# A change to a kernel

A Trainium2 kernel in raw Bass. Each change is traced through the code before it is run; then its result is given, and at the end why.

## The inputs

From the reference program:

~~~python
kernel_name = 'mk_xattn_seq_d4_seqx_r4_974c2d'
~~~

The reference program's inputs, by name, type and shape:

~~~text
x: float32 [4, 1024, 256]
ctx_1024: float32 [4, 77, 256]
mask_1x1xSxS_bk0: bool [1, 1, 1024, 1024]
L0_xattn_sa_wq: float32 [256, 256]
L0_xattn_sa_bq: float32 [256]
L0_xattn_sa_wk: float32 [256, 256]
L0_xattn_sa_bk: float32 [256]
L0_xattn_sa_wv: float32 [256, 256]
L0_xattn_sa_bv: float32 [256]
L0_xattn_sa_wo: float32 [256, 256]
L0_xattn_sa_bo: float32 [256]
L0_xattn_ca_wq: float32 [256, 256]
L0_xattn_ca_bq: float32 [256]
L0_xattn_ca_wk: float32 [256, 256]
L0_xattn_ca_bk: float32 [256]
L0_xattn_ca_wv: float32 [256, 256]
L0_xattn_ca_bv: float32 [256]
L0_xattn_ca_wo: float32 [256, 256]
L0_xattn_ca_bo: float32 [256]
L0_xattn_ff_w1: float32 [256, 1024]
L0_xattn_ff_b1: float32 [1024]
L0_xattn_ff_w2: float32 [1024, 256]
L0_xattn_ff_b2: float32 [256]
L0_xattn_ln1_g: float32 [256]
L0_xattn_ln1_b: float32 [256]
L0_xattn_ln2_g: float32 [256]
L0_xattn_ln2_b: float32 [256]
L0_xattn_ln3_g: float32 [256]
L0_xattn_ln3_b: float32 [256]
L1_xattn_Wq: float32 [3, 256, 256]
L1_xattn_bq: float32 [3, 256]
L1_xattn_Wk: float32 [3, 256, 256]
L1_xattn_bk: float32 [3, 256]
L1_xattn_Wv: float32 [3, 256, 256]
L1_xattn_bv: float32 [3, 256]
L1_xattn_gamma: float32 [3, 256]
L1_xattn_beta: float32 [3, 256]
L1_xattn_Wff: float32 [3, 256, 256]
L1_xattn_bff: float32 [3, 256]
L2_xattn_Wq: float32 [256, 256]
L2_xattn_bq: float32 [256]
L2_xattn_Wk: float32 [256, 256]
L2_xattn_bk: float32 [256]
L2_xattn_Wv: float32 [256, 256]
L2_xattn_bv: float32 [256]
L2_xattn_Wo: float32 [256, 256]
L2_xattn_bo: float32 [256]
L2_xattn_gamma: float32 [256]
L2_xattn_beta: float32 [256]
L3_xattn_Wq: float32 [256, 256]
L3_xattn_bq: float32 [256]
L3_xattn_Wk: float32 [256, 256]
L3_xattn_bk: float32 [256]
L3_xattn_Wv: float32 [256, 256]
L3_xattn_bv: float32 [256]
L3_xattn_ln_gamma: float32 [256]
L3_xattn_ln_beta: float32 [256]
~~~

## The kernel

This version passes the check below. Parts that the changes do not touch are left out, as marked.

~~~python
from contextlib import ExitStack
import concourse.bass as bass
from concourse import mybir
F32 = mybir.dt.float32
F32R = mybir.dt.float32r
BF16 = mybir.dt.bfloat16
U8 = mybir.dt.uint8
I32 = mybir.dt.int32
ALU = mybir.AluOpType
ACT = mybir.ActivationFunctionType
AX = mybir.AxisListType
P = 128
B, T, D = 4, 1024, 256
C = 77
TILES = T // P
HALF = 512
FH = D // P
FF = 4 * D
BIG = 1e30
LOWEST = -1e29
NEG = -4294967295.0
PAD = 64
RING = [0, 1, 2, 3, 6]
KM, ACC, DEN = 0, 6, 7
QM_RING = {16: [4, 5, 7], 64: [4, 5]}
SETS = 3
LEAD = {16: 5, 64: 3}
PAIR = {16: 2, 64: 1}
STACK_DMAS = {16: 4, 64: 4}
PBUFS = 6
class Attention:
    def __init__(self, number, dh, own, relu, masked, scale):
        self.number, self.dh, self.own, self.relu, self.masked, self.scale = number, dh, own, relu, masked, scale
        self.keyed = relu
        self.heads = D // dh
ATTENTIONS = [Attention(0, 16, True, False, True, 0.25), Attention(1, 16, False, False, False, 0.25),
# ... lines 37 to 39 left out
UNIT = FH * D
PHASE_UNITS = [4, 4, 8, 4, 4, 4, 4, 3]
PHASE_AT = [sum(PHASE_UNITS[:i]) * UNIT for i in range(8)]
ROWS = 4
LN_COL = [0, 2, 4]
FF_COL = 6
QK_COL = 10
VECTORS = QK_COL + 2 * len(ATTENTIONS)
class Counts:
    def __init__(self):
        self.job = self.act = self.dve = self.kq = 0
        self.slot = self.exp = self.turn = 0
        self.qm = self.m = self.placed = 0
        self.joined = self.keys = 0
        self.pv = self.acc = 0
        self.ln = self.xn = self.x = self.xb = 0
        self.bd = self.ms = self.pads = self.sums = 0
        self.stacked = (0,) * SETS
        self.phase = 0
class Step:
    def __init__(self, n, kind, a=None, by=None, bank=0, reuse=None, free=None, first=False, last=False,
                 g=0, c=0, hl=0, half=0, pair=0, head=0, t=0, tile=0, f=0, side="", source="", scaled=None,
                 part=0, row=0, into="", eps=None, own=False, buf=0, units=None):
        self.kind, self.a, self.by, self.bank, self.reuse, self.free = kind, a, by, bank, reuse, free
        self.first, self.last, self.g, self.c, self.hl, self.half, self.pair = first, last, g, c, hl, half, pair
        self.head, self.t, self.tile, self.f, self.side, self.source, self.scaled = head, t, tile, f, side, source, scaled
        self.part, self.row, self.into, self.eps, self.own, self.buf, self.units = part, row, into, eps, own, buf, units
        self.job, self.act, self.dve, self.kq, self.slot, self.exp = n.job, n.act, n.dve, n.kq, n.slot, n.exp
        self.turn, self.qm, self.m, self.placed, self.pv, self.acc = n.turn, n.qm, n.m, n.placed, n.pv, n.acc
        self.ln, self.xn, self.x, self.xb, self.bd, self.ms = n.ln, n.xn, n.x, n.xb, n.bd, n.ms
        self.pads, self.sums, self.stacked, self.phase, self.joined, self.keys = n.pads, n.sums, n.stacked, n.phase, n.joined, n.keys
        self.pv_before = 0
def schedule():
# ... lines 73 to 76 left out
    def put(kind, **place):
        steps.append(Step(n, kind, **place))
    def job(kind, by, **kw):
        n.job += 1
        n.act += by == "act"
        n.dve += by in ("dve", "both")
        n.kq += by == "both"
        jobs[n.job] = (n.act, n.dve)
        put(kind, by=by, bank=RING[(n.job - 1) % len(RING)], reuse=jobs.get(n.job - len(RING), (0, 0)), **kw)
    def turn_in(source, scaled=None, xn=0):
        for half in range(2):
            for f in range(FH):
                job("to_features", "act", source=source, scaled=scaled, half=half, f=f)
    def norm(kind, eps):
        n.ln += 1
        put("norm", into=kind, eps=eps)
        n.xn += TILES * (kind == "features")
        n.x += TILES * (kind == "x")
    def take_slot():
        n.slot += 1
        return slots.get(n.slot - 2, (0, 0))
    def attend(a):
        if not a.own:
            prepare_context(a)
        put("begin_attention", a=a)
        if a.own:
            n.pads += 1
            put("pads", a=a)
        if not a.relu and a.number < 6:
            n.xb += 1
            put("bias_x", row=1)
        if a.own:
            self_attention(a)
        elif a.dh == 16:
            cross_attention_16(a)
        else:
            cross_attention_64(a)
        put("end_attention", a=a)
    def km(a, **kw):
        free = take_slot()
        n.exp += 1
        slots[n.slot] = (n.exp, n.turn)
        put("km", a=a, free=free, buf=(n.exp - 1) % PBUFS, **kw)
    def pv(a, last, units, **kw):
        n.pv += 1
        n.acc += last
        for u in units:
            pv_of_exp[u] = n.pv
        put("pv", a=a, last=last, units=units, **kw)
    def turn(a, **kw):
        if a.own or a.dh == 64:
            free = take_slot()
            n.turn += 1
            slots[n.slot] = (n.exp, n.turn)
            put("turn", a=a, free=(*free, 0), bank=KM + 2 * ((n.slot - 1) % 2), **kw)
        else:
            used, place = take_qm_bank(a)
            n.turn += 1
            used.append((0, 0, n.turn))
            put("turn", a=a, **place, **kw)
    def take_qm_bank(a):
        if a not in qm_banks:
            qm_banks.clear()
            qm_banks[a] = []
        used, ring = qm_banks[a], QM_RING[a.dh]
        return used, dict(bank=ring[len(used) % len(ring)],
                          free=used[-len(ring)] if len(used) >= len(ring) else (0, 0, 0))
    def qm(a, **kw):
        used, place = take_qm_bank(a)
        n.qm += 1
        used.append((n.qm, 0, 0))
        put("qm", a=a, **place, **kw)
    def m(a, **kw):
        used, place = take_qm_bank(a)
        n.m += 1
        used.append((0, n.m, 0))
        put("m", a=a, **place, **kw)
        if a.own:
            n.placed += 16 * PAIR[a.dh]
    qm_banks = {}
    def stack(a, g):
        dmas = 16 * PAIR[a.dh] * (STACK_DMAS[a.dh] if a.own else 2)
        n.stacked = tuple(c + dmas * (i == g % SETS) for i, c in enumerate(n.stacked))
        put("stack", a=a, g=g)
    pv_of_exp = {}
    def kq(a, side, f, half):
        job("project_kq", "both", a=a, side=side, f=f, half=half)
    def v(a, t):
        job("project_v", "dve", a=a, t=t)
    def self_attention(a):
        per = PAIR[a.dh]
        groups = a.heads // per
        units = TILES * per
        for half in range(2):
            kq(a, "k", 0, half)
        for half in range(2):
# ... lines 173 to 176 left out
        exp0 = n.exp
        maxima = iter([(g, i) for g in range(groups) for i in range(units)])
        def take_maxima(tiles=1):
            for _ in range(tiles):
                g, i = next(maxima, (0, None))
                if i is not None:
                    for half in range(2):
                        qm(a, g=g, tile=i, half=half)
                    if i == units - 1:
                        n.joined += 1
                        put("join", a=a, g=g)
# ... lines 188 to 217 left out
        turn(a, g=groups - 1)
    def prepare_context(a):
        n.pads += 1
        put("pads", a=a)
        for f in range(FH):
            kq(a, "k", f, 0)
        v(a, 0)
        n.bd += 1
        put("spread_keys", a=a)
        if a.dh == 16:
            n.keys += 16 * 2 * a.heads
            put("stack_keys", a=a)
# ... lines 230 to 237 left out
        def rows(g):
            n.stacked = tuple(c + 32 * (i == g % SETS) for i, c in enumerate(n.stacked))
            put("rows", a=a, g=g)
# ... lines 241 to 265 left out
        turn(a, g=groups - 2)
        pv(a, True, [n.exp - 1, n.exp], g=groups - 1, c=0)
        turn(a, g=groups - 1)
    def cross_attention_64(a):
# ... lines 270 to 278 left out
        m(a, half=0)
# ... lines 280 to 282 left out
        for half in range(2):
            for g in range(a.heads // group):
# ... lines 285 to 292 left out
                pv(a, True, units, half=half, g=g)
# ... lines 294 to 297 left out
        turn(a, **pending)
    def phase(number):
        n.phase = number
        put("phase")
    def next_phase():
        put("phase_end")
    put("load")
    job("to_features_ctx", "act")
    for p in range(2):
        phase(p)
        norm("features", 1e-5)
        turn_in("xn", LN_COL[p])
        attend(ATTENTIONS[p])
        turn_in("attended")
        for t in range(TILES):
            job("add_projected", "dve", t=t)
        next_phase()
    phase(2)
    norm("features", 1e-5)
    turn_in("xn", LN_COL[2])
# ... lines 318 to 320 left out
        for half in range(2):
            job("hidden", "act", f=f, half=half)
    for t in range(TILES):
        job("add_hidden", "dve", t=t)
    next_phase()
    for p in range(3, 6):
        phase(p)
        n.sums += 1
        put("sums", own=p > 3)
        if p > 3:
            job("key_row", "act", part=0)
            job("key_row", "act", part=1)
        turn_in("x")
        attend(ATTENTIONS[p - 1])
        n.x += 1
        put("add_attended")
        norm("x", None)
        turn_in("x")
        for t in range(TILES):
            job("leaky", "dve", t=t)
        next_phase()
    phase(6)
    turn_in("x")
    attend(ATTENTIONS[5])
    turn_in("attended")
    for t in range(TILES):
        job("add_projected", "dve", t=t)
    norm("x", 1e-5)
    next_phase()
    phase(7)
    turn_in("x")
    attend(ATTENTIONS[6])
    n.x += 1
    put("add_attended")
    norm("x", 1e-6)
    next_phase()
    put("store")
# ... lines 358 to 361 left out
def attention_stack(nc, x, ctx_in, mask, mask_t, weights, rows, vectors, out):
# ... lines 363 to 367 left out
    with ctx:
        def sb(name, shape, dt=F32):
            return ctx.enter_context(nc.sbuf_tensor(name, shape, dt))
        def sem(name):
            cleared_each_batch.append(ctx.enter_context(nc.semaphore(name)))
            return cleared_each_batch[-1]
        cleared_each_batch = []
        X = sb("X", [P, TILES, D])
        XN = sb("XN", [P, TILES, D])
        HT = sb("HT", [P, FH, T])
        QK = sb("QK", [P, 4, FH, T], F32R)
        VP = sb("VP", [P, 4096 + PBUFS * T])
        STACK = sb("STACK", [P, 4 * SETS, T], F32R)
        MASK_Q = sb("MASK_Q", [P, TILES, T], BF16)
        MASK_K = sb("MASK_K", [P, TILES, T], BF16)
        W = [sb("W_even", [P, 8 * UNIT]), sb("W_odd", [P, 4 * UNIT])]
        R = [sb("R_even", [P, ROWS, D]), sb("R_odd", [P, ROWS, D])]
        KEY_ROW = sb("KEY_ROW", [P, T], BF16)
        CT = sb("CT", [P, FH, C])
        COL = sb("COL", [P, FH, VECTORS])
        ACCS = sb("ACCS", [P, 2, HALF])
        CX = ACCS[0:C, 0, 0:D]
        TMP = sb("TMP", [P, HALF])
        VEC = TMP[0:VECTORS, 0:D]
# ... lines 392 to 397 left out
        half_power = sb("half_power", [P, 2, TILES])
        stats = sb("stats", [P, TILES, 6])
        mv = sb("mv", [P, TILES, 2])
        var = sb("var", [P, TILES])
        rstd = sb("rstd", [P, TILES])
        M = sb("M", [P, 2, 2, 16])
        MJ = sb("MJ", [P, 2, 16])
        MC = sb("MC", [P, P])
        MT = sb("MT", [P, 2, P], F32R)
        MTC = TMP[:, 0:P]
        REC = sb("REC", [P, 16])
        SUM = sb("SUM", [P, 16])
        rowsum = sb("rowsum", [P, TILES])
# ... lines 411 to 418 left out
        PS = ctx.enter_context(nc.psum_tensor("PS", [P, 8, HALF], F32))
        V = VP[:, 0:4096]
        V16 = V.rearrange("p (c h e) -> p c h e", h=16, e=32)
        V64 = VP[:, 0:TILES * D].rearrange("p (c n) -> p c n", c=TILES)
        PR = VP[:, 4096:4096 + PBUFS * T].rearrange("p (u n) -> p u n", u=PBUFS)
        HID = VP[:, 0:FF // P * T].rearrange("p (f n) -> p f n", f=FF // P)
        WORDS = VP[:, 0:2 * TILES * T // 4].bitcast(I32).rearrange("p (a t n) -> p a t n", a=2, t=TILES)
        RAW = VP[:, 0:2 * TILES * T // 4].bitcast(U8).rearrange("p (a t n) -> p a t n", a=2, t=TILES)
        def spread(a, i, f):
            if a.dh == 16:
                return STACK[:, 4 + 2 * f, 0:8 * C].rearrange("p (h k) -> p h k", h=8)
            return KBD[:, i, f, 0:2, :]
        def stacked_keys(head):
            return STACK[:, 2 * (head // 8), head % 8 * C:(head % 8 + 1) * C]
        KBD = STACK[:, 0:4, :].rearrange("p a n -> p (a n)")[:, 0:4 * 8 * C].rearrange(
            "p (a f h k) -> p a f h k", a=2, f=FH, h=8)
        MS = STACK[:, 4, :].rearrange("p (a n) -> p a n", a=2)
        OF_HEAD = STACK[:, 5, 0:4 * C].rearrange("p (h k) -> p h k", h=4)
        DUMP = TMP[:, :].bitcast(BF16)
        loaded = sem("loaded")
        weights_in = [sem("weights_even"), sem("weights_odd")]
        job_filled = sem("job_filled")
        act_emptied = sem("act_emptied")
        dve_emptied = sem("dve_emptied")
        hi_written = sem("hi_written")
        xn_ready = sem("xn_ready")
        x_ready = sem("x_ready")
        var_ready = sem("var_ready")
        rstd_ready = sem("rstd_ready")
# ... lines 448 to 462 left out
        attended = sem("attended")
# ... lines 464 to 470 left out
        pool_chain = sem("pool_chain")
        stored = sem("stored")
        constants = ctx.enter_context(nc.semaphore("constants"))
        set_up = ctx.enter_context(nc.semaphore("set_up"))
        masks_in = ctx.enter_context(nc.semaphore("masks_in"))
        vectors_in = ctx.enter_context(nc.semaphore("vectors_in"))
        vectors_turned = ctx.enter_context(nc.semaphore("vectors_turned"))
        ended = ctx.enter_context(nc.semaphore("ended"))
        cleared = ctx.enter_context(nc.semaphore("cleared"))
        CONSTANTS = 1
        block = ctx.enter_context(nc.Block())
        def w(s, unit, k, lo, hi):
            base = unit * UNIT + k * D
            return W[s.phase % 2][:, base + lo:base + hi]
        def copy_of(s, group):
            return group % 2 if s.a.dh == 16 else 0
        def wait_weights(engine, s):
            engine.wait_ge(weights_in[s.phase % 2], 32 * (s.phase // 2 + 1))
        def r(s, row, parts=P):
            return R[s.phase % 2][0:parts, row, :]
        @block.sync
        def _(sp):
# ... lines 493 to 495 left out
            with nc.sync.Fori(0, B) as b:
                def load_weights(phase):
                    lo, size = PHASE_AT[phase], PHASE_UNITS[phase] * UNIT
                    sp.dma_start(W[phase % 2][:, 0:size], weights[:, lo:lo + size])\
                        .then_inc(weights_in[phase % 2], 16)
                    sp.dma_start(R[phase % 2][:, :, :], rows[phase:phase + 1].to_broadcast([P, ROWS, D]))\
                        .then_inc(weights_in[phase % 2], 16)
                for s in steps:
                    if s.kind == "phase_end" and s.phase + 2 < 8:
                        sp.wait_ge(phase_done, s.phase + 1)
                        load_weights(s.phase + 2)
                    elif s.kind == "load":
                        sp.dma_start(X[:, :, :], x[b].rearrange("(t p) d -> p t d", p=P)).then_inc(loaded, 16)
                        sp.dma_start(CX[:, :], ctx_in[b]).then_inc(loaded, 16)
                        load_weights(0)
                        load_weights(1)
# ... lines 512 to 567 left out
                    elif s.kind == "store":
                        sp.wait_ge(x_ready, s.x)
                        sp.dma_start(out[b].rearrange("(t p) d -> p t d", p=P), X[:, :, :]).then_inc(stored, 16)
                sp.wait_ge(stored, 16)
                sp.wait_ge(ended, 4 * b + 4)
                sp.sem_inc(stored, 1)
                for semaphore in cleared_each_batch:
                    sp.sem_clear(semaphore)
                sp.sem_inc(cleared, 1)
        @block.gpsimd
        def _(pool):
            made = [0]
            def then(ins):
                made[0] += 1
                ins.then_inc(set_up, 1)
                pool.wait_ge(set_up, made[0])
# ... lines 584 to 599 left out
            for t in range(8):
                then(nc.gpsimd.affine_select(out=of_head[:, :], in_=of_head[:, :], compare_op=ALU.not_equal,
                                             fill=1.0, base=-16 * t, pattern=[[-1, 16]], channel_multiplier=1))
            nc.gpsimd.drain().then_inc(constants, 1)
            with nc.gpsimd.Fori(0, B) as b:
                links = [0]
                def link(ins):
                    links[0] += 1
                    ins.then_inc(pool_chain, 1)
                    pool.wait_ge(pool_chain, links[0])
                for s in steps:
                    if s.kind == "norm":
                        pool.wait_ge(var_ready, s.ln)
                        nc.gpsimd.tensor_tensor(rstd[:, :], var[:, :], half_power[:, 1 if s.eps is None else 0, :],
                                                ALU.pow).then_inc(rstd_ready, 1)
                        pool.wait_ge(rstd_ready, s.ln)
                    elif s.kind == "bias_x":
                        pool.wait_ge(xn_ready, s.xn)
                        pool.wait_ge(job_filled, s.job)
                        wait_weights(pool, s)
                        nc.gpsimd.tensor_tensor(
                            X[:, :, :], X[:, :, :], R[s.phase % 2][:, s.row:s.row + 1, :].to_broadcast([P, TILES, D]),
                            ALU.add).then_inc(x_biased, 1)
                        pool.wait_ge(x_biased, s.xb)
                    elif s.kind == "pads":
                        pool.wait_ge(job_filled, s.job)
# ... lines 626 to 657 left out
        def _(pe):
# ... lines 659 to 666 left out
            with nc.tensor.Fori(0, B) as b:
                for s in steps:
# ... lines 669 to 689 left out
                    elif k == "to_features":
                        source = X if s.source == "x" else XN
                        for i in range(4):
                            t = 4 * s.half + i
                            if s.source == "xn":
                                pe.wait_ge(xn_ready, s.xn - TILES + t + 1)
                            elif i == 0 and s.source == "x":
                                pe.wait_ge(dve_emptied, s.dve)
                                if s.x:
                                    pe.wait_ge(x_ready, s.x)
                            last = nc.tensor.transpose(bank[:, i * P:(i + 1) * P], source[:, t, s.f * P:(s.f + 1) * P],
                                                       ident[:, :])
                        last.then_inc(job_filled, 1)
                    elif k == "key_row":
                        pe.wait_ge(diag_done, 4 * (2 * (s.phase - 4) + s.part + 1))
                        for i in range(4):
                            last = nc.tensor.matmul(bank[:, i * P:(i + 1) * P], ones[:, :], diag[:, i, :],
# ... lines 707 to 922 left out
        def _(act):
# ... lines 924 to 927 left out
            with nc.scalar.Fori(0, B) as b:
                for s in steps:
# ... lines 930 to 954 left out
                    elif k == "hidden":
# ... lines 956 to 986 left out
        def _(dve):
# ... lines 988 to 992 left out
            with nc.vector.Fori(0, B) as b:
                chain = [0]
                def link(ins):
                    chain[0] += 1
                    ins.then_inc(dve_chain, 1)
                def settle():
                    dve.wait_ge(dve_chain, chain[0])
                for s in steps:
# ... lines 1001 to 1016 left out
                    elif k == "sums":
                        dve.wait_ge(dve_emptied, s.dve)
                        link(nc.vector.tensor_reduce(rowsum[:, :], X[:, :, :], AX.X, ALU.add))
                        settle()
                        link(nc.vector.tensor_scalar(qmask[:, :], rowsum[:, :], 0.0, None, ALU.not_equal))
                        link(nc.vector.tensor_scalar(kneg[:, :], rowsum[:, :], 0.0, NEG, ALU.is_equal, ALU.mult))
                        settle()
                        nc.vector.tensor_scalar(kneg_raw[:, :], kneg[:, :], 8.0, None, ALU.mult).then_inc(sums_done, 1)
                        dve.wait_ge(sums_done, s.sums)
                    elif k == "key_row":
                        if s.part == 1:
                            dve.wait_ge(job_filled, s.job - 1)
                        for i in range(4):
                            t = 4 * s.part + i
                            nc.vector.tensor_scalar(diag[:, i, :], ident[:, :], kneg_raw[:, t:t + 1], None,
                                                    ALU.mult).then_inc(diag_done, 1)
                    elif k == "norm":
                        settle()
                        dve.wait_ge(dve_emptied, s.dve) if s.dve else None
                        for t in range(TILES):
                            link(nc.vector.bn_stats(stats[:, t, :], X[:, t, :]))
                        settle()
                        for t in range(TILES):
                            link(nc.vector.bn_aggr(mv[:, t, :], stats[:, t, :]))
                        settle()
                        if s.eps is None:
                            nc.vector.tensor_scalar(var[:, :], mv[:, :, 1], D / (D - 1.0), None,
                                                    ALU.mult).then_inc(var_ready, 1)
                        else:
                            nc.vector.tensor_scalar(var[:, :], mv[:, :, 1], s.eps, None, ALU.add).then_inc(var_ready, 1)
                        dve.wait_ge(rstd_ready, s.ln)
                        scale = rstd
                        if s.eps is None:
                            link(nc.vector.tensor_scalar(var[:, :], rstd[:, :], 1e-8, None, ALU.add))
                            settle()
                            link(nc.vector.reciprocal(SUM[:, 0:TILES], var[:, :]))
                            settle()
                            scale = SUM
                        if s.into == "features":
                            dve.wait_ge(job_filled, s.job)
                            for t in range(TILES):
                                nc.vector.tensor_scalar(XN[:, t, :], X[:, t, :], mv[:, t, 0:1], scale[:, t:t + 1],
                                                        ALU.subtract, ALU.mult).then_inc(xn_ready, 1)
                        else:
                            gamma = 1 if s.phase in (3, 4, 5, 7) else 2
                            for t in range(TILES):
                                link(nc.vector.scalar_tensor_tensor(
                                    out=XN[:, t, :], in0=X[:, t, :], scalar=mv[:, t, 0:1], in1=r(s, gamma),
                                    op0=ALU.subtract, op1=ALU.mult))
                            settle()
                            for t in range(TILES):
                                nc.vector.scalar_tensor_tensor(
                                    out=X[:, t, :], in0=XN[:, t, :], scalar=scale[:, t:t + 1], in1=r(s, gamma + 1),
                                    op0=ALU.mult, op1=ALU.add).then_inc(x_ready, 1)
                            dve.wait_ge(x_ready, s.x)
# ... lines 1072 to 1140 left out
                    elif k == "m":
# ... lines 1142 to 1152 left out
                        else:
# ... lines 1154 to 1156 left out
                            nc.vector.tensor_tensor(
                                MS[:, s.half, :].rearrange("p (t n) -> p t n", t=4),
                                MTC[:, :].rearrange("p (o n) -> p o n", o=1).to_broadcast([P, 4, P]),
                                block16[:, 4 * s.half:4 * s.half + 4].rearrange("p (t o) -> p t o", o=1)
                                .to_broadcast([P, 4, P]), ALU.mult).then_inc(m_spread, 1)
                            dve.wait_ge(m_spread, s.ms)
                    elif k == "turn":
                        dve.wait_ge(turned, s.turn)
                        if s.turn > 1:
                            dve.wait_ge(attended, s.turn - 1)
                        bank = s.bank
                        if s.a.dh == 16:
# ... lines 1169 to 1172 left out
                            for hl in range(2):
                                head = 2 * s.g + hl
                                for half in range(2):
                                    j = 2 * hl + half
                                    last = nc.vector.tensor_tensor(
                                        XN[:, 4 * half:4 * half + 4, 16 * head:16 * head + 16], vals[:, :, j, 0:16],
                                        rec[:, :, j, :].to_broadcast([P, 4, 16]), ALU.mult)
                            last.then_inc(attended, 1)
                        else:
                            vals = PS[:, bank, :].rearrange("p (k j e) -> p k j e", k=4, j=2)
# ... lines 1183 to 1202 left out
                            for j in range(2):
# ... lines 1204 to 1208 left out
                                last = nc.vector.tensor_tensor(
                                    dst, vals[:, :, j, :], to[:, :, j:j + 1].to_broadcast([P, 4, 64]), ALU.mult)
                            last.then_inc(attended, 1)
                    elif k == "end_attention":
                        dve.wait_ge(attended, s.turn)
                    elif k == "add_attended":
                        nc.vector.tensor_tensor(X[:, :, :], X[:, :, :], XN[:, :, :], ALU.add).then_inc(x_ready, 1)
                        dve.wait_ge(x_ready, s.x)
                    elif k in ("add_projected", "add_hidden"):
                        if s.t == 0:
                            dve.wait_ge(x_biased, s.xb)
                        nc.vector.tensor_tensor(X[:, s.t, :], bank[:, 0:D], X[:, s.t, :], ALU.add)\
                            .then_inc(dve_emptied, 1)
                    elif k == "leaky":
                        link(nc.vector.tensor_tensor(TMP[:, 0:D], bank[:, 0:D], r(s, 3), ALU.add))
# ... lines 1224 to 1235 left out
def kernel(**inputs):
# ... lines 1237 to 1239 left out
    def get(name):
        return np.asarray(inputs[name])
    def matrix(a):
        k = a.shape[0] // P
        return a.reshape(k, P, a.shape[1]).transpose(1, 0, 2).reshape(P, -1)
    l0, l1, l2, l3 = (f"L{i}_xattn_" for i in range(4))
# ... lines 1246 to 1257 left out
    vectors = [get(l0 + n) for n in ("ln1_g", "ln1_b", "ln2_g", "ln2_b", "ln3_g", "ln3_b")]
# ... lines 1259 to 1262 left out
    vectors = np.stack(vectors)
# ... lines 1264 to 1269 left out
    args = [nc.dram_tensor(n, a.shape, mybir.dt.from_np(a.dtype), kind="ExternalInput").ap() for n, a in arrays.items()]
    args.append(nc.dram_tensor("out", (B, T, D), F32, kind="ExternalOutput").ap())
# ... lines 1272 to 1275 left out
~~~

## The check

Each version is built for the chip and then run in the instruction-level simulator with its race detector on. The run must end, and the outputs must be finite and agree with the reference within bounds. A version can fail by a data race, a semaphore race, a deadlock, NaN or inf, wrong values, a read of memory that it has not written, or a refusal by the build. The simulator fills memory that was never written with NaN and refuses most reads of bytes that still belong to an earlier tile.

## Change 1, to the kernel above

~~~diff
--- before.py
+++ after.py
@@ -44,12 +44,15 @@
 LN_COL = [0, 2, 4]
 FF_COL = 6
 QK_COL = 10
-VECTORS = QK_COL + 2 * len(ATTENTIONS)
+NORM_COL = {3: QK_COL + 2 * len(ATTENTIONS)}
+NORM_COL.update({p: NORM_COL[3] + 2 * (p - 3) for p in (4, 5, 6)})
+VECTORS = NORM_COL[6] + 2
 class Counts:
     def __init__(self):
         self.job = self.act = self.dve = self.kq = 0
         self.slot = self.exp = self.turn = 0
         self.qm = self.m = self.placed = 0
+        self.rowsums = self.scaled = self.scaled_pool = 0
         self.joined = self.keys = 0
         self.pv = self.acc = 0
         self.ln = self.xn = self.x = self.xb = 0
@@ -59,15 +62,16 @@
 class Step:
     def __init__(self, n, kind, a=None, by=None, bank=0, reuse=None, free=None, first=False, last=False,
                  g=0, c=0, hl=0, half=0, pair=0, head=0, t=0, tile=0, f=0, side="", source="", scaled=None,
-                 part=0, row=0, into="", eps=None, own=False, buf=0, units=None):
+                 part=0, row=0, after=0, eps=None, own=False, buf=0, units=None):
         self.kind, self.a, self.by, self.bank, self.reuse, self.free = kind, a, by, bank, reuse, free
         self.first, self.last, self.g, self.c, self.hl, self.half, self.pair = first, last, g, c, hl, half, pair
         self.head, self.t, self.tile, self.f, self.side, self.source, self.scaled = head, t, tile, f, side, source, scaled
-        self.part, self.row, self.into, self.eps, self.own, self.buf, self.units = part, row, into, eps, own, buf, units
+        self.part, self.row, self.after, self.eps, self.own, self.buf, self.units = part, row, after, eps, own, buf, units
         self.job, self.act, self.dve, self.kq, self.slot, self.exp = n.job, n.act, n.dve, n.kq, n.slot, n.exp
         self.turn, self.qm, self.m, self.placed, self.pv, self.acc = n.turn, n.qm, n.m, n.placed, n.pv, n.acc
         self.ln, self.xn, self.x, self.xb, self.bd, self.ms = n.ln, n.xn, n.x, n.xb, n.bd, n.ms
         self.pads, self.sums, self.stacked, self.phase, self.joined, self.keys = n.pads, n.sums, n.stacked, n.phase, n.joined, n.keys
+        self.rowsums, self.scaled, self.scaled_pool = n.rowsums, n.scaled, n.scaled_pool
         self.pv_before = 0
 def schedule():
     steps = []
@@ -83,25 +87,43 @@
         n.kq += by == "both"
         jobs[n.job] = (n.act, n.dve)
         put(kind, by=by, bank=RING[(n.job - 1) % len(RING)], reuse=jobs.get(n.job - len(RING), (0, 0)), **kw)
-    def turn_in(source, scaled=None, xn=0):
-        for half in range(2):
-            for f in range(FH):
-                job("to_features", "act", source=source, scaled=scaled, half=half, f=f)
-    def norm(kind, eps):
+    def turn_in(source, half, scaled=None, after=0):
+        for f in range(FH):
+            job("to_features", "act", source=source, scaled=scaled, half=half, f=f, after=after)
+    def stats(half, eps):
         n.ln += 1
-        put("norm", into=kind, eps=eps)
-        n.xn += TILES * (kind == "features")
-        n.x += TILES * (kind == "x")
+        rstd_at[half] = n.ln
+        put("stats", half=half, eps=eps)
+    def normalise(half, eps):
+        n.xn += 4
+        put("normalise", half=half, eps=eps, after=rstd_at[half])
+        xn_at[half] = n.xn
+    def scale_x(half, side, row):
+        if side == "pool":
+            n.scaled_pool += 1
+        else:
+            n.scaled += 1
+        put("scale_x", half=half, side=side, row=row)
+    def add_tiles(kind, eps=None):
+        for t in range(TILES):
+            job(kind, "dve", t=t)
+            dve_at[t] = n.dve
+            if kind != "add_projected" and n.phase < 5:
+                n.rowsums += 1
+                put("rowsum", t=t, after=n.dve)
+            if eps is not None and t == 4:
+                stats(0, eps)
+            if eps is not None and t == 6:
+                normalise(0, eps)
+        if eps is not None:
+            stats(1, eps)
+            normalise(1, eps)
+    rstd_at, xn_at, dve_at = {}, {}, {}
     def take_slot():
         n.slot += 1
         return slots.get(n.slot - 2, (0, 0))
     def attend(a):
-        if not a.own:
-            prepare_context(a)
         put("begin_attention", a=a)
-        if a.own:
-            n.pads += 1
-            put("pads", a=a)
         if not a.relu and a.number < 6:
             n.xb += 1
             put("bias_x", row=1)
@@ -174,6 +196,9 @@
         for g in range(SETS):
             if g * per * a.dh < P:
                 stack(a, g)
+        if a.keyed:
+            for part in range(2):
+                job("key_row", "act", part=part)
         exp0 = n.exp
         maxima = iter([(g, i) for g in range(groups) for i in range(units)])
         def take_maxima(tiles=1):
@@ -217,8 +242,6 @@
         pv(a, True, [n.exp - k for k in range(per)][::-1], g=groups - 1, c=TILES - 1)
         turn(a, g=groups - 1)
     def prepare_context(a):
-        n.pads += 1
-        put("pads", a=a)
         for f in range(FH):
             kq(a, "k", f, 0)
         v(a, 0)
@@ -290,6 +313,8 @@
                         qm(a, tile=t, f=f)
                 if pending:
                     turn(a, **pending)
+                    if half == 1 and g == 0:
+                        stats(0, None)
                 pv(a, True, units, half=half, g=g)
                 pending = dict(half=half, g=g)
             if half == 0:
@@ -301,60 +326,83 @@
         put("phase")
     def next_phase():
         put("phase_end")
+    def prepare(number, a):
+        n.pads += 1
+        put("pads", a=a)
+        if not a.own:
+            here = n.phase
+            phase(number)
+            prepare_context(a)
+            n.phase = here
     put("load")
     job("to_features_ctx", "act")
+    phase(0)
+    prepare(0, ATTENTIONS[0])
+    for half in range(2):
+        stats(half, 1e-5)
+    for half in range(2):
+        normalise(half, 1e-5)
     for p in range(2):
-        phase(p)
-        norm("features", 1e-5)
-        turn_in("xn", LN_COL[p])
+        for half in range(2):
+            turn_in("xn", half, LN_COL[p], xn_at[half])
         attend(ATTENTIONS[p])
-        turn_in("attended")
-        for t in range(TILES):
-            job("add_projected", "dve", t=t)
+        if p == 0:
+            prepare(1, ATTENTIONS[1])
+        for half in range(2):
+            turn_in("attended", half)
+        add_tiles("add_projected", eps=1e-5)
         next_phase()
-    phase(2)
-    norm("features", 1e-5)
-    turn_in("xn", LN_COL[2])
+        phase(p + 1)
+    for half in range(2):
+        turn_in("xn", half, LN_COL[2], xn_at[half])
     n.xb += 1
     put("bias_x", row=0)
     for f in range(FF // P):
         for half in range(2):
             job("hidden", "act", f=f, half=half)
-    for t in range(TILES):
-        job("add_hidden", "dve", t=t)
+    add_tiles("add_hidden")
     next_phase()
+    prepare(3, ATTENTIONS[2])
     for p in range(3, 6):
         phase(p)
+        for half in range(2):
+            turn_in("x", half, after=dve_at[4 * half + 3])
         n.sums += 1
         put("sums", own=p > 3)
-        if p > 3:
-            job("key_row", "act", part=0)
-            job("key_row", "act", part=1)
-        turn_in("x")
         attend(ATTENTIONS[p - 1])
-        n.x += 1
-        put("add_attended")
-        norm("x", None)
-        turn_in("x")
-        for t in range(TILES):
-            job("leaky", "dve", t=t)
+        prepare(p + 1, ATTENTIONS[p])
+        for half in range(1 if p == 3 else 0, 2):
+            stats(half, None)
+        for half in range(2):
+            normalise(half, None)
+        for half in range(2):
+            turn_in("xn", half, NORM_COL[p], xn_at[half])
+        scale_x(0, "dve", row=1)
+        scale_x(1, "pool", row=1)
+        add_tiles("leaky")
         next_phase()
     phase(6)
-    turn_in("x")
+    for half in range(2):
+        turn_in("x", half, after=dve_at[4 * half + 3])
     attend(ATTENTIONS[5])
-    turn_in("attended")
-    for t in range(TILES):
-        job("add_projected", "dve", t=t)
-    norm("x", 1e-5)
+    prepare(7, ATTENTIONS[6])
+    for half in range(2):
+        turn_in("attended", half)
+    add_tiles("add_projected", eps=1e-5)
+    for half in range(2):
+        turn_in("xn", half, NORM_COL[6], xn_at[half])
+    scale_x(0, "dve", row=2)
+    scale_x(1, "pool", row=2)
     next_phase()
     phase(7)
-    turn_in("x")
     attend(ATTENTIONS[6])
-    n.x += 1
-    put("add_attended")
-    norm("x", 1e-6)
+    for half in range(2):
+        stats(half, 1e-6)
+    for half in range(2):
+        normalise(half, 1e-6)
+        scale_x(half, "dve", row=1)
+        put("store", half=half)
     next_phase()
-    put("store")
     for s in steps:
         if s.kind == "km":
             s.pv_before = pv_of_exp.get(s.exp - PBUFS, 0)
@@ -442,7 +490,9 @@
         dve_emptied = sem("dve_emptied")
         hi_written = sem("hi_written")
         xn_ready = sem("xn_ready")
-        x_ready = sem("x_ready")
+        rowsummed = sem("rowsummed")
+        x_scaled = sem("x_scaled")
+        x_scaled_pool = sem("x_scaled_pool")
         var_ready = sem("var_ready")
         rstd_ready = sem("rstd_ready")
         x_biased = sem("x_biased")
@@ -503,6 +553,8 @@
                 for s in steps:
                     if s.kind == "phase_end" and s.phase + 2 < 8:
                         sp.wait_ge(phase_done, s.phase + 1)
+                        if s.scaled_pool:
+                            sp.wait_ge(x_scaled_pool, s.scaled_pool)
                         load_weights(s.phase + 2)
                     elif s.kind == "load":
                         sp.dma_start(X[:, :, :], x[b].rearrange("(t p) d -> p t d", p=P)).then_inc(loaded, 16)
@@ -566,9 +618,10 @@
                             sp.dma_start(row.bitcast(F32), MT[hl * TILES:(hl + 1) * TILES, s.m % 2, :].bitcast(F32))\
                                 .then_inc(m_placed, 16)
                     elif s.kind == "store":
-                        sp.wait_ge(x_ready, s.x)
-                        sp.dma_start(out[b].rearrange("(t p) d -> p t d", p=P), X[:, :, :]).then_inc(stored, 16)
-                sp.wait_ge(stored, 16)
+                        sp.wait_ge(x_scaled, s.scaled)
+                        sp.dma_start(out[b].rearrange("(t p) d -> p t d", p=P)[:, 4 * s.half:4 * s.half + 4, :],
+                                     X[:, 4 * s.half:4 * s.half + 4, :]).then_inc(stored, 16)
+                sp.wait_ge(stored, 32)
                 sp.wait_ge(ended, 4 * b + 4)
                 sp.sem_inc(stored, 1)
                 for semaphore in cleared_each_batch:
@@ -601,6 +654,7 @@
                 then(nc.gpsimd.affine_select(out=of_head[:, :], in_=of_head[:, :], compare_op=ALU.not_equal,
                                              fill=1.0, base=-16 * t, pattern=[[-1, 16]], channel_multiplier=1))
             nc.gpsimd.drain().then_inc(constants, 1)
+            pool.wait_ge(masks_in, 33)
             with nc.gpsimd.Fori(0, B) as b:
                 links = [0]
                 def link(ins):
@@ -608,11 +662,22 @@
                     ins.then_inc(pool_chain, 1)
                     pool.wait_ge(pool_chain, links[0])
                 for s in steps:
-                    if s.kind == "norm":
+                    if s.kind == "stats":
                         pool.wait_ge(var_ready, s.ln)
-                        nc.gpsimd.tensor_tensor(rstd[:, :], var[:, :], half_power[:, 1 if s.eps is None else 0, :],
+                        tiles = slice(4 * s.half, 4 * s.half + 4)
+                        nc.gpsimd.tensor_tensor(rstd[:, tiles], var[:, tiles],
+                                                half_power[:, 1 if s.eps is None else 0, tiles],
                                                 ALU.pow).then_inc(rstd_ready, 1)
                         pool.wait_ge(rstd_ready, s.ln)
+                    elif s.kind == "scale_x" and s.side == "pool":
+                        pool.wait_ge(xn_ready, s.xn)
+                        tiles = slice(4 * s.half, 4 * s.half + 4)
+                        gamma, beta = (R[s.phase % 2][:, row:row + 1, :].to_broadcast([P, 4, D])
+                                       for row in (s.row, s.row + 1))
+                        link(nc.gpsimd.tensor_tensor(X[:, tiles, :], XN[:, tiles, :], gamma, ALU.mult))
+                        nc.gpsimd.tensor_tensor(X[:, tiles, :], X[:, tiles, :], beta, ALU.add)\
+                            .then_inc(x_scaled_pool, 1)
+                        pool.wait_ge(x_scaled_pool, s.scaled_pool)
                     elif s.kind == "bias_x":
                         pool.wait_ge(xn_ready, s.xn)
                         pool.wait_ge(job_filled, s.job)
@@ -622,6 +687,8 @@
                             ALU.add).then_inc(x_biased, 1)
                         pool.wait_ge(x_biased, s.xb)
                     elif s.kind == "pads":
+                        if s.turn:
+                            pool.wait_ge(attended, s.turn)
                         pool.wait_ge(job_filled, s.job)
                         if s.a.dh == 16:
                             for plane in range(4 * SETS):
@@ -692,11 +759,9 @@
                         for i in range(4):
                             t = 4 * s.half + i
                             if s.source == "xn":
-                                pe.wait_ge(xn_ready, s.xn - TILES + t + 1)
+                                pe.wait_ge(xn_ready, s.after - 3 + i)
                             elif i == 0 and s.source == "x":
-                                pe.wait_ge(dve_emptied, s.dve)
-                                if s.x:
-                                    pe.wait_ge(x_ready, s.x)
+                                pe.wait_ge(dve_emptied, s.after)
                             last = nc.tensor.transpose(bank[:, i * P:(i + 1) * P], source[:, t, s.f * P:(s.f + 1) * P],
                                                        ident[:, :])
                         last.then_inc(job_filled, 1)
@@ -952,6 +1017,12 @@
                         nc.scalar.activation(QK[:, part, s.f, s.half * HALF:s.half * HALF + n], bank[:, 0:n],
                                              ACT.Relu if s.a.relu else ACT.Identity,
                                              bias=COL[:, s.f, col:col + 1]).then_inc(hi_written, 1)
+                    elif k == "rowsum":
+                        act.wait_ge(dve_emptied, s.after)
+                        if s.t > 1:
+                            act.wait_ge(rowsummed, s.rowsums - 2)
+                        nc.scalar.activation(ACCS[:, s.t % 2, 0:D], X[:, s.t, :], ACT.Copy,
+                                             accum_out=rowsum[:, s.t:s.t + 1]).then_inc(rowsummed, 1)
                     elif k == "hidden":
                         col = FF_COL + s.f // 2
                         nc.scalar.activation(HID[:, s.f, s.half * HALF:(s.half + 1) * HALF], bank, ACT.Relu,
@@ -1015,9 +1086,7 @@
                             link(nc.vector.tensor_scalar(cdiag[:, i, :], ident[0:C, 0:C], cneg_raw[:, 0:1], None,
                                                          ALU.mult))
                     elif k == "sums":
-                        dve.wait_ge(dve_emptied, s.dve)
-                        link(nc.vector.tensor_reduce(rowsum[:, :], X[:, :, :], AX.X, ALU.add))
-                        settle()
+                        dve.wait_ge(rowsummed, s.rowsums)
                         link(nc.vector.tensor_scalar(qmask[:, :], rowsum[:, :], 0.0, None, ALU.not_equal))
                         link(nc.vector.tensor_scalar(kneg[:, :], rowsum[:, :], 0.0, NEG, ALU.is_equal, ALU.mult))
                         settle()
@@ -1030,45 +1099,46 @@
                             t = 4 * s.part + i
                             nc.vector.tensor_scalar(diag[:, i, :], ident[:, :], kneg_raw[:, t:t + 1], None,
                                                     ALU.mult).then_inc(diag_done, 1)
-                    elif k == "norm":
+                    elif k == "stats":
                         settle()
-                        dve.wait_ge(dve_emptied, s.dve) if s.dve else None
-                        for t in range(TILES):
+                        if s.dve:
+                            dve.wait_ge(dve_emptied, s.dve)
+                        tiles = range(4 * s.half, 4 * s.half + 4)
+                        for t in tiles:
                             link(nc.vector.bn_stats(stats[:, t, :], X[:, t, :]))
                         settle()
-                        for t in range(TILES):
+                        for t in tiles:
                             link(nc.vector.bn_aggr(mv[:, t, :], stats[:, t, :]))
                         settle()
+                        tiles = slice(4 * s.half, 4 * s.half + 4)
                         if s.eps is None:
-                            nc.vector.tensor_scalar(var[:, :], mv[:, :, 1], D / (D - 1.0), None,
+                            nc.vector.tensor_scalar(var[:, tiles], mv[:, tiles, 1], D / (D - 1.0), None,
                                                     ALU.mult).then_inc(var_ready, 1)
                         else:
-                            nc.vector.tensor_scalar(var[:, :], mv[:, :, 1], s.eps, None, ALU.add).then_inc(var_ready, 1)
-                        dve.wait_ge(rstd_ready, s.ln)
+                            nc.vector.tensor_scalar(var[:, tiles], mv[:, tiles, 1], s.eps, None,
+                                                    ALU.add).then_inc(var_ready, 1)
+                    elif k == "normalise":
+                        dve.wait_ge(rstd_ready, s.after)
+                        tiles = slice(4 * s.half, 4 * s.half + 4)
                         scale = rstd
                         if s.eps is None:
-                            link(nc.vector.tensor_scalar(var[:, :], rstd[:, :], 1e-8, None, ALU.add))
+                            link(nc.vector.tensor_scalar(SUM[:, tiles], rstd[:, tiles], 1e-8, None, ALU.add))
                             settle()
-                            link(nc.vector.reciprocal(SUM[:, 0:TILES], var[:, :]))
+                            link(nc.vector.reciprocal(REC[:, tiles], SUM[:, tiles]))
                             settle()
-                            scale = SUM
-                        if s.into == "features":
-                            dve.wait_ge(job_filled, s.job)
-                            for t in range(TILES):
-                                nc.vector.tensor_scalar(XN[:, t, :], X[:, t, :], mv[:, t, 0:1], scale[:, t:t + 1],
-                                                        ALU.subtract, ALU.mult).then_inc(xn_ready, 1)
-                        else:
-                            gamma = 1 if s.phase in (3, 4, 5, 7) else 2
-                            for t in range(TILES):
-                                link(nc.vector.scalar_tensor_tensor(
-                                    out=XN[:, t, :], in0=X[:, t, :], scalar=mv[:, t, 0:1], in1=r(s, gamma),
-                                    op0=ALU.subtract, op1=ALU.mult))
-                            settle()
-                            for t in range(TILES):
-                                nc.vector.scalar_tensor_tensor(
-                                    out=X[:, t, :], in0=XN[:, t, :], scalar=scale[:, t:t + 1], in1=r(s, gamma + 1),
-                                    op0=ALU.mult, op1=ALU.add).then_inc(x_ready, 1)
-                            dve.wait_ge(x_ready, s.x)
+                            scale = REC
+                        dve.wait_ge(job_filled, s.job)
+                        for t in range(4 * s.half, 4 * s.half + 4):
+                            nc.vector.tensor_scalar(XN[:, t, :], X[:, t, :], mv[:, t, 0:1], scale[:, t:t + 1],
+                                                    ALU.subtract, ALU.mult).then_inc(xn_ready, 1)
+                    elif k == "scale_x" and s.side == "dve":
+                        dve.wait_ge(xn_ready, s.xn)
+                        tiles = slice(4 * s.half, 4 * s.half + 4)
+                        gamma, beta = (R[s.phase % 2][:, row:row + 1, :].to_broadcast([P, 4, D])
+                                       for row in (s.row, s.row + 1))
+                        link(nc.vector.tensor_tensor(X[:, tiles, :], XN[:, tiles, :], gamma, ALU.mult))
+                        settle()
+                        nc.vector.tensor_tensor(X[:, tiles, :], X[:, tiles, :], beta, ALU.add).then_inc(x_scaled, 1)
                     elif k == "project_kq":
                         dve.wait_ge(hi_written, s.kq)
                         n = HALF if s.side == "q" or s.a.own else C
@@ -1161,6 +1231,7 @@
                                 .to_broadcast([P, 4, P]), ALU.mult).then_inc(m_spread, 1)
                             dve.wait_ge(m_spread, s.ms)
                     elif k == "turn":
+                        adds = s.a.relu or s.a.number == 6
                         dve.wait_ge(turned, s.turn)
                         if s.turn > 1:
                             dve.wait_ge(attended, s.turn - 1)
@@ -1178,6 +1249,7 @@
                                         XN[:, 4 * half:4 * half + 4, 16 * head:16 * head + 16], vals[:, :, j, 0:16],
                                         rec[:, :, j, :].to_broadcast([P, 4, 16]), ALU.mult)
                             last.then_inc(attended, 1)
+                            tiles, cols = slice(0, TILES), slice(32 * s.g, 32 * s.g + 32)
                         else:
                             vals = PS[:, bank, :].rearrange("p (k j e) -> p k j e", k=4, j=2)
                             sums = PS[:, bank + 1, :].rearrange("p (k c j e) -> p k c j e", k=4, c=2, j=2)
@@ -1209,17 +1281,28 @@
                                 last = nc.vector.tensor_tensor(
                                     dst, vals[:, :, j, :], to[:, :, j:j + 1].to_broadcast([P, 4, 64]), ALU.mult)
                             last.then_inc(attended, 1)
+                            if s.a.own:
+                                tiles, cols = slice(0, TILES), slice(64 * s.g, 64 * s.g + 64)
+                            else:
+                                tiles, cols = slice(4 * s.half, 4 * s.half + 4), slice(128 * s.g, 128 * s.g + 128)
+                        if adds:
+                            dve.wait_ge(attended, s.turn)
+                            if s.scaled_pool:
+                                dve.wait_ge(x_scaled_pool, s.scaled_pool)
+                            link(nc.vector.tensor_tensor(X[:, tiles, cols], X[:, tiles, cols], XN[:, tiles, cols],
+                                                         ALU.add))
                     elif k == "end_attention":
                         dve.wait_ge(attended, s.turn)
-                    elif k == "add_attended":
-                        nc.vector.tensor_tensor(X[:, :, :], X[:, :, :], XN[:, :, :], ALU.add).then_inc(x_ready, 1)
-                        dve.wait_ge(x_ready, s.x)
                     elif k in ("add_projected", "add_hidden"):
                         if s.t == 0:
                             dve.wait_ge(x_biased, s.xb)
                         nc.vector.tensor_tensor(X[:, s.t, :], bank[:, 0:D], X[:, s.t, :], ALU.add)\
                             .then_inc(dve_emptied, 1)
                     elif k == "leaky":
+                        if s.t == 0:
+                            dve.wait_ge(x_scaled, s.scaled)
+                        if s.t == 4:
+                            dve.wait_ge(x_scaled_pool, s.scaled_pool)
                         link(nc.vector.tensor_tensor(TMP[:, 0:D], bank[:, 0:D], r(s, 3), ALU.add))
                         settle()
                         link(nc.vector.scalar_tensor_tensor(out=TMP[:, D:2 * D], in0=TMP[:, 0:D], scalar=0.2,
@@ -1260,6 +1343,8 @@
     vectors += [get(l0 + n) for n in ("sa_bq", "sa_bk", "ca_bq", "ca_bk")]
     vectors += [get(l1 + n)[i] for i in range(3) for n in ("bq", "bk")]
     vectors += [get(l + n) for l in (l2, l3) for n in ("bq", "bk")]
+    vectors += [get(l1 + n)[i] for i in range(3) for n in ("gamma", "beta")]
+    vectors += [get(l2 + n) for n in ("gamma", "beta")]
     vectors = np.stack(vectors)
     mask = np.ascontiguousarray(get("mask_1x1xSxS_bk0").reshape(T, T))
     mask, mask_t = (np.ascontiguousarray(a).view(np.int32) for a in (mask, mask.T))
~~~

### Trace

1. Diff in order.
- `VECTORS` grows by four gamma/beta pairs, columns 24 to 31 of `COL`.
- `Counts` and `Step` gain `rowsums`, `scaled`, `scaled_pool`, `after`.
- `norm` splits into `stats` and `normalise` per half; `scale_x` and `add_tiles` are new.
- `key_row` moves into `self_attention`.
- `pads` and `prepare_context` move into `prepare`, run ahead of the phase; `stats(0, None)` enters `cross_attention_64`.
- SP: a `x_scaled_pool` wait before weight loads; two half stores, wait 32.
- Pool: `masks_in` wait, half `pow`, `scale_x` over X, XN, R; pads wait `attended`.
- PE: `to_features` waits on `s.after`.
- ACT: `rowsum` into `ACCS`, `rowsum`.
- DVE: half stats, normalise with SUM/REC, scale_x, adds of XN into X inside `turn`, waits in `leaky`.
- Host: eight more vectors.

2. Columns. `QK_COL + 14` is 24. `NORM_COL` is 24, 26, 28, 30 and `VECTORS` is 32. The host appends 3*2 + 2 = 8 vectors in gamma, beta order. `VEC = TMP[0:VECTORS, 0:D]` has 32 of 128 partitions. This agrees.

3. Are early weights present? `prepare(1, ...)` sets phase 1, loaded at the start. `prepare(3, ...)` follows the load after phase 1. `prepare(6, ...)` in phase 5 follows `phase_end` 4, and `prepare(7, ...)` in phase 6 follows `phase_end` 5. Parities match. The handling of the "phase" step itself is left out.

4. Stats and normalise, first trips. `stats(0)` is ln=1, `stats(1)` is ln=2. DVE raises `var_ready` to 1 and 2; Pool computes `rstd[:, 0:4]`, then `rstd[:, 4:8]`. `normalise(0)` waits `rstd_ready` 1 and raises `xn_ready` to 4. PE tile i of half 0 waits `s.after - 3 + i` = 1, 2, 3, 4. Half 1 has after=8 and waits 5 to 8. This closes.

5. Middle trip in `add_tiles`: `stats(0)` after t=4 waits for the count through t=4, so tiles 0 to 3 are complete. `normalise(0)` after t=6 waits `job_filled, s.job`, so the transposes of attended XN are done. `normalise(1)` comes after t=7. No XN write runs ahead of PE here.

6. Does the `stats(0, None)` in `cross_attention_64` read a finished X half? In phase 3 the pending turn at half 1, g=0 is the last group of half 0. Its add is linked, and `stats` begins with `settle()`. The range beginning at 1 for p == 3 matches this. If attention 6 were also a cross attention of width 64, an extra `stats` would rewrite `var` with no `rstd_ready` wait; the attention list is left out, so that stays open.

7. Row sums. `rowsum` on ACT waits `dve_emptied, s.after`, then writes `ACCS[:, t % 2, 0:D]`, with the t-2 write covered by `rowsummed`. `add_tiles` emits eight in each of phases 2, 3 and 4, giving 8, 16, 24. `sums` waits those totals before reading, so later adds into X are also behind the ACT reads. `ACT.Copy` with an accumulator is within what the Trainium skill, "ScalarE: Activation LUTs", describes. Closed.

8. `key_row` order: DVE runs `sums` before `attend`, so `kneg_raw` exists; the `diag_done` count is still 4, 8, 12, 16 over phases 4 and 5. The bank use depends partly on left-out lines.

9. `scale_x` in phases 3 to 5. DVE handles X tiles 0-3 and Pool tiles 4-7, both from XN. `leaky` at t=0 waits `x_scaled`; at t=4 it waits `x_scaled_pool`. Thus Pool has finished reading XN before the next phase's `turn` writes XN. SP also waits for Pool's R reads before reloading. Pool's two chained operations have `link` between them. Counts of Pool after phases 3, 4, 5 are 1, 2, 3. Closed.

10. `scale_x` in phase 6 makes the Pool count 4. No `leaky` follows: `next_phase()`, `phase(7)`, `attend(ATTENTIONS[6])` come at once. Pool's first operation reads `XN[:, 4:8, :]`. What makes DVE's first `turn` of phase 7 wait for it? Before it writes, `turn` prints `dve.wait_ge(turned, s.turn)` and `dve.wait_ge(attended, s.turn - 1)`. Then, for width 16, it writes `XN[:, 4 * half:4 * half + 4, 16 * head:16 * head + 16]`, half=1 touching tiles 4-7. Width 64 also writes its result through `dst`, partly left out. Only afterwards comes `dve.wait_ge(x_scaled_pool, s.scaled_pool)` with value 4.

11. Could `turned` carry Pool's completion indirectly? Phase 7's queries come from HT, filled by transposes of XN that wait for `xn_ready`. Pool's `pads` and any `spread_keys` for attention 6 are in `prepare(7, ...)`, ahead of `scale_x` in Pool's stream, so their semaphores say nothing about it. SP's `phase_end` wait requires `s.phase + 2 < 8`; at phase 6 that is 8, so it is skipped. `weights_in` for phase 7 was raised earlier. No printed edge leads from `scale_x` to the XN write. Pool's remaining steps and the `phase_end` branch are left out, so an unseen edge is possible.

12. The same transition for the DVE half: `scale_x(0, "dve", row=2)` ends with `.then_inc(x_scaled, 1)`, not a `link`. The phase 7 turn then reads `X[:, tiles, cols]` after waits on `turned`, `attended` and `x_scaled_pool`, none on `x_scaled`; the `attended` count it waits for comes from a DVE instruction later than `scale_x`. The Trainium skill, "VectorE: DVE Perf Modes", says that the pipeline drain does not make a same-engine read after write safe, while it also reports that one intervening operation removed the stale read. Many operations intervene, so data is likely right. A drain in the unseen `phase_end` branch could order this pair, though a DVE drain could not order Pool's read.

13. Last trip, stores. `scale_x` half 0 and half 1 raise `x_scaled`; each store waits `s.scaled`. Two DMAs give 32, and `sp.wait_ge(stored, 32)` asks for the full total. Closed.

14. Weighing: counts and weights agree, and no cycle appears, since every new wait names an earlier step. The foremost fault is Pool's phase 6 read of XN tiles 4-7 against DVE's phase 7 write, guarded too late by `x_scaled_pool`. Timing probably keeps the values correct, but an ordering check should report the pair. The forecast is a data race, tempered by the left-out lines.

Verdict before the run: it fails with a data race (chance of passing: 32 in 100).

### Result

The version failed with a data race.

~~~text
RaceCondition: Single-core race (core 0)
WRITE(XN) without proper synchronization with prior op READ(XN) which is Pool instruction #116, but this WRITE is only synchronized with Pool instructions through #115.
Prior Instruction I-942 :  PL TensorTensor wait:S[xn_ready]>=56 out=[dt.float32@X_set+1024:[[2048, 128], [1, 1024]]] in=[dt.float32@XN_set+1024:[[2048, 128], [1, 1024]], dt.float32@R_even_set+512:[[1024, 128], [0, 4], [1, 256]]] op=AluOpType.mult  update:S[pool_chain]++1
Current Instruction I-9971 : DVE TensorTensor out=[dt.float32@XN_set+1024:[[2048, 128], [256, 4], [1, 16]]] in=[dt.float32@PS_set+2592:[[4096, 128], [128, 4], [1, 16]], dt.float32@REC_set+1:[[16, 128], [4, 4], [0, 16]]] op=AluOpType.mult 
~~~

## Trying a fix

Step 10 found it: Pool I-942, waiting for `xn_ready` 56, reads `XN` from element 1024 (tile 4); DVE I-9971 writes there. It is synchronized through Pool #115, the read is #116. The `x_scaled_pool` wait must precede `turn`'s writes. Step 12's pair gets a wait on `x_scaled` too.

~~~diff
--- before.py
+++ after.py
@@ -1233,4 +1233,8 @@
                     elif k == "turn":
                         adds = s.a.relu or s.a.number == 6
+                        if adds and s.scaled_pool:
+                            dve.wait_ge(x_scaled_pool, s.scaled_pool)
+                        if adds and s.scaled:
+                            dve.wait_ge(x_scaled, s.scaled)
                         dve.wait_ge(turned, s.turn)
                         if s.turn > 1:
@@ -1288,6 +1292,4 @@
                         if adds:
                             dve.wait_ge(attended, s.turn)
-                            if s.scaled_pool:
-                                dve.wait_ge(x_scaled_pool, s.scaled_pool)
                             link(nc.vector.tensor_tensor(X[:, tiles, cols], X[:, tiles, cols], XN[:, tiles, cols],
                                                          ALU.add))
~~~

In phase 7 both counts are 4, and both `scale_x` steps of phase 6 come earlier, so the waits are reachable and add no cycle. Pool's reads of `XN` and both engines' writes of `X` now precede every access in `turn`. In phases 4 and 5 `leaky` has already waited for the same counts. What remains is a later fault that the first report hid: the final stores, the half statistics of phase 7 or the second batch, partly in left-out lines. Chance of passing: 82 in 100.

The patched version gave wrong values.

~~~text
output 0 (4, 1024, 256): relative error 9.347e-01 (under 2e-2 is asked for); farthest at (3, 482, 16): 1.8626257181167603 for -4.023994445800781
~~~

### A second try, on top of the first

The first race is gone, and a value fault that it hid now shows: output 0 is off by 9.347e-01, with no ordering report. `Step.__init__` first stores its argument in `self.scaled`, the `COL` column that `turn_in` passes. The change then adds `self.rowsums, self.scaled, self.scaled_pool = n.rowsums, n.scaled, n.scaled_pool`, which overwrites it with the count of DVE `scale_x` steps. So columns 0, 2, 4, 24, 26, 28, 30 become 0, 0, 0, 0, 1, 2, 3, and `None`, meant for the "x" and "attended" turns, becomes a number too. The left-out ACT branch likely takes its scale and bias from there. The count needs its own name in `Step`, with all readers of it following: the store, `leaky` and the wait added in `turn`. Renaming the column instead would need left-out lines.

~~~diff
--- before.py
+++ after.py
@@ -72,5 +72,5 @@
         self.ln, self.xn, self.x, self.xb, self.bd, self.ms = n.ln, n.xn, n.x, n.xb, n.bd, n.ms
         self.pads, self.sums, self.stacked, self.phase, self.joined, self.keys = n.pads, n.sums, n.stacked, n.phase, n.joined, n.keys
-        self.rowsums, self.scaled, self.scaled_pool = n.rowsums, n.scaled, n.scaled_pool
+        self.rowsums, self.scaled_dve, self.scaled_pool = n.rowsums, n.scaled, n.scaled_pool
         self.pv_before = 0
 def schedule():
@@ -619,5 +619,5 @@
                                 .then_inc(m_placed, 16)
                     elif s.kind == "store":
-                        sp.wait_ge(x_scaled, s.scaled)
+                        sp.wait_ge(x_scaled, s.scaled_dve)
                         sp.dma_start(out[b].rearrange("(t p) d -> p t d", p=P)[:, 4 * s.half:4 * s.half + 4, :],
                                      X[:, 4 * s.half:4 * s.half + 4, :]).then_inc(stored, 16)
@@ -1235,6 +1235,6 @@
                         if adds and s.scaled_pool:
                             dve.wait_ge(x_scaled_pool, s.scaled_pool)
-                        if adds and s.scaled:
-                            dve.wait_ge(x_scaled, s.scaled)
+                        if adds and s.scaled_dve:
+                            dve.wait_ge(x_scaled, s.scaled_dve)
                         dve.wait_ge(turned, s.turn)
                         if s.turn > 1:
@@ -1303,5 +1303,5 @@
                     elif k == "leaky":
                         if s.t == 0:
-                            dve.wait_ge(x_scaled, s.scaled)
+                            dve.wait_ge(x_scaled, s.scaled_dve)
                         if s.t == 4:
                             dve.wait_ge(x_scaled_pool, s.scaled_pool)
~~~

`s.scaled` again holds the column or `None`, so the seven normalised turns get their own gamma and beta and the plain turns get none. The three readers keep the same counts, 1 to 4 in phases 3 to 6 and 5 and 6 at the stores, so the ordering that just ran clean is unchanged. The risk is a further value fault under this one, such as the order of the new host vectors or the early statistics in phase 3. Chance of passing: 92 in 100.

The patched version passed the check.

The patched version passes, so both faults are cured in the simulator; it was not run on a chip. Pool's part of `scale_x` may no longer overlap the start of an adding `turn`. The `x_scaled` wait was never tested alone, and the ACT branch named as likely stays a guess. The last run does show that some left-out line reads `s.scaled`, since every printed reader of the count kept its value. The last forecast says "1 to 4 in phases 3 to 6": the waits name 1 to 3 in `leaky` and, in `turn`, 1, 2 and 4 in phases 4, 5 and 7.

## Why change 1 failed

Two rules decide the case. Engines run independently and order only through semaphores, as the Trainium skill, "Trainium Architecture — The Big Picture", states; a wait protects only what comes after it. Before the change no printed Pool line read `XN`: Pool's part of `norm` was only the `pow`, and DVE did the arithmetic of `norm` on `XN`.

The second rule is Python's: an attribute holds its last assignment. `Step.__init__` set `self.scaled` to the column, and until the change nothing in it wrote that name again; `Counts` had no `scaled`. Since every step took the counter afterwards, the column was lost before any engine code was built. No ordering check can see this, because each wait still named a valid count.

A chip is exposed to both. Whether Pool would be late enough there to read wrong values is not run, but the wrong columns are fixed at build time.

The trace in hindsight. The forecast of a data race was right. Step 10 decided it, and step 11 sought another edge; the message settles its doubt, for no unseen line orders the pair. It also shows the 16-wide form of `turn`, likely attention 6, so step 6's extra `stats` would not arise there.

The trace missed the second fault. Step 1 lists `scaled` among what `Step` gains, though `Step` already had an attribute of that name, and step 2 checks the column numbers without following them to `s.scaled`. Step 14's "Timing probably keeps the values correct" is a guess, and the values were wrong for another reason.

Step 12's pair, X read after `x_scaled`, was not reported in any run. The `attended` wait before the read, raised by a DVE instruction later than `scale_x`, already orders it, so the added wait is not shown to be needed. Steps 3, 6, 8, 10, 11 and 12 leaned partly on left-out lines.

To carry over. When a change moves work to another engine, list every buffer that work reads as well as writes, and check that a wait stands before the next overwrite of each buffer it reads and before the next read or write of each buffer it writes, including in the one phase that lacks the usual consumer. When it adds an attribute, search the class for the same name first.
